# A change to a kernel

A Trainium2 kernel in raw Bass. Each change is traced through the code before it is run; then its result is given, and at the end why.

## The inputs

From the reference program:

~~~python
kernel_name = 'mk_metaformer_d2_conv_nchw256_r4_e6bd26'
~~~

The reference program's inputs, by name, type and shape:

~~~text
x: float32 [8, 64, 32, 32]
L0_conv_Wq: float32 [128, 64]
L0_conv_bq: float32 [128]
L0_conv_Wk: float32 [16, 64]
L0_conv_bk: float32 [16]
L0_conv_Wv: float32 [16, 64]
L0_conv_bv: float32 [16]
L0_conv_Wout: float32 [64, 128]
L0_conv_bout: float32 [64]
L0_ffn_Wr: float32 [64, 8]
L0_ffn_br: float32 [8]
L0_ffn_W1: float32 [8, 64, 128]
L0_ffn_b1: float32 [8, 128]
L0_ffn_W2: float32 [8, 128, 64]
L0_ffn_b2: float32 [8, 64]
L0_ffn_gamma: float32 [64]
L0_ffn_beta: float32 [64]
L1_conv_weight: float32 [64, 64, 3, 3]
L1_ffn_gate_w: float32 [64, 8]
L1_ffn_gate_b: float32 [8]
L1_ffn_W1: float32 [8, 64, 128]
L1_ffn_b1: float32 [8, 128]
L1_ffn_W2: float32 [8, 128, 64]
L1_ffn_b2: float32 [8, 64]
~~~

## The kernel

This version passes the check below. Parts that the changes do not touch are left out, as marked.

~~~python
from contextlib import ExitStack
import numpy as np
import concourse.bass as bass
from concourse import mybir
F32 = mybir.dt.float32
F32R = mybir.dt.float32r
I32 = mybir.dt.int32
ALU = mybir.AluOpType
ACT = mybir.ActivationFunctionType
X = mybir.AxisListType.X
B, C, H, W = 8, 64, 32, 32
S = H * W
P = 128
TILES = S // P
PAIRS = B // 2
HEADS, KD = 8, 16
E, F = 8, 128
UNITS = 4 * PAIRS
UT_ = 2
HALF = S // 2
# ... lines 21 to 23 left out
K_ID, K_CEN, K_IC, K_HEAD, K_REV, K_PAIR, K_HL = 0, 128, 256, 512, 520, 528, 530
# ... lines 25 to 27 left out
class Steps:
    def __init__(self, eng, sem, base):
        self.eng, self.sem, self.base, self.n = eng, sem, base, 0
    def done(self, instruction):
        instruction.then_inc(self.sem, 1)
        self.n += 1
    def wait(self):
        self.eng.wait_ge(self.sem, self.base + self.n)
def ge(eng, sem, value):
    if not isinstance(value, int) or value > 0:
        eng.wait_ge(sem, value)
# ... lines 39 to 52 left out
    vec=(
        "a_normalise+1 b_probs f_gated9-1 b_first f_gated10-1 b_second b_weights f_gated11-1 a_sum+2 f_gated12-1 "
        "f_gated13-1 a_ss0+2 f_gated14-1 f_gated15-1 a_zn+2 b_residual+1 b_centre+1 f_gated0 f_gated1 b_ss+1 "
        "a_residual+2 f_gated2 f_gated3 b_normalise+1 f_gated4 a_centre+2 f_gated5 f_gated6 a_ss1+2 b_logits+1 "
        "f_gated7 f_gated8"
    ).split(),
# ... lines 59 to 65 left out
ATTENTION_PLAN = dict(
    pool=(
        "qnorm0 rstd2_2-1 qnorm1 ulo2-1 rstd2_3-1 rstd1_0+1 ulo3-1 rstd1_1+1 rstd2_0 qnorm2 ulo0 rstd2_1 qnorm3 "
        "ulo1"
    ).split(),
    pe=(
# ... lines 72 to 78 stand in the diff
        "sum_squares2_1 query_sum3 key_max+1 normalise2_1 query_max1+1 query_sum0+1 key_norm+1 sum_squares2_2 "
        "query_sum1+1 pick_context+1 normalise2_2 block_diagonal+1 set_layer0+1 set_layer1-1 set_conv "
        "sum_squares2_3 sum_squares1_0+2 query_max2+1 normalise2_3 sum_squares1_1+2 normalise1_0+2 set_bq+2 "
        "query_sum2+1"
    ).split(),
    act=(
# ... lines 85 to 91 stand in the diff
def parts_of(plan):
    for token in plan:
        name = token.rstrip("0123456789").rstrip("+-") if "+" in token or "-" in token else token
# ... lines 95 to 99 left out
def periods(eng, plan, parts):
    def image_exists(name, b, ahead):
        return 0 <= b + ahead < B
    assert sorted(parts) == sorted(name for name, _ in parts_of(plan))
    for b in range(-MOST_AHEAD, MOST_AHEAD):
        period(b, b % 2, plan, parts, image_exists)
    with eng.Fori(0, (B - 2 * MOST_AHEAD) // 2) as i:
        for par in range(2):
            period(eng.snap(2 * i + (MOST_AHEAD + par)), par, plan, parts, lambda name, b, ahead: True)
    for b in range(B - MOST_AHEAD, B + MOST_AHEAD):
        period(b, b % 2, plan, parts, image_exists)
def pair_periods(name, parts):
    parts, plan = dict(parts), ATTENTION_PLAN[name]
    assert sorted(parts) == sorted(name for name, _ in parts_of(plan))
    for p in range(-MOST_AHEAD, PAIRS + MOST_AHEAD):
        period(p, p % 2, plan, parts,
               lambda name, p, ahead: p + ahead == 0 or 0 < p + ahead < PAIRS and not name.startswith("set_"))
def largest(vec, steps, p, n, vals, rev, m, eq, rank, q, onehot):
    wide = [p, n, E]
    steps.wait()
    steps.done(vec.tensor_reduce(m, vals, X, ALU.max))
    steps.wait()
    if n == 1:
        steps.done(vec.scalar_tensor_tensor(rank, vals, m, rev.unsqueeze(1), ALU.is_equal, ALU.mult))
    else:
        steps.done(vec.tensor_tensor(eq, vals, m.unsqueeze(2).broadcast_to(wide), ALU.is_equal))
        steps.wait()
        steps.done(vec.tensor_tensor(rank, eq, rev.unsqueeze(1).broadcast_to(wide), ALU.mult))
    steps.wait()
    steps.done(vec.tensor_reduce(q, rank, X, ALU.max))
    steps.wait()
    steps.done(vec.tensor_tensor(onehot, rank, q.unsqueeze(2).broadcast_to(wide), ALU.is_equal))
def without(vec, steps, rest, first, probs):
    steps.wait()
    steps.done(vec.scalar_tensor_tensor(rest, first, -2.0, probs, ALU.mult, ALU.add))
def build(nc, x, consts, wqb, bq2, wkv, bkv, wout, bout2, wr, br, w1a, b1a, w2ta, b2ta, gammab, betab,
          wconv, wcs, gw, gbb, w1b, b1b, w2b, b2b, selb, out):
    ctx = ExitStack()
    with ctx:
        def sb(name, shape, dt=F32):
            return ctx.enter_context(nc.sbuf_tensor(name, shape, dt))
# ... lines 141 to 144 left out
        K = sb("K", [P, K_N])
        ident = K[:, K_ID:K_ID + P]
        cen = K[:, K_CEN:K_CEN + P]
        ic = K[:, K_IC:K_IC + 256]
# ... lines 149 to 154 left out
        ones = sb("ones", [E, P])
# ... lines 156 to 168 left out
        W1A = sb("W1A", [P, E, 2, F], F32R)
        B1A = sb("B1A", [F, E])
        HB = sb("HB", [F, 2, HALF])
# ... lines 172 to 178 stand in the diff
        WC = sb("WC", [P, 3, 5, C], F32R)
        WCS = W1stage[:, 0:5, :].rearrange("p a n -> p (a n)")[:, 0:C * TAPS]
        CSCALE = sb("CSCALE", [P, 1])
# ... lines 182 to 193 left out
        XC = sb("XC", [P, PAIRS, S])
        T = sb("T", [P, B, TILES, C])
        U = sb("U", [P, B, TILES, C])
        UTR = sb("UTR", [P, B, S], F32R)
        XR = T[:, :, :, :].rearrange("p (q i) t c -> p q (i t c)", i=2)
        usum = sb("usum", [P, B, 4])
# ... lines 200 to 205 left out
        KV = sb("KV", [C, S])
# ... lines 207 to 215 left out
        QS = sb("QS", [P, 2, 512])
# ... lines 217 to 219 left out
        SQ2 = sb("SQ2", [P, 2, 4, C])
# ... lines 221 to 224 left out
        pow_half = sb("pow_half", [P, 2 * TILES])
        u8 = sb("u8", [P, E])
        R = sb("R", [E, 32, E])
# ... lines 228 to 240 stand in the diff
        W2S = sb("W2S", [F, 2, C])
        HA = XC[:, 0:2, :]
        ZA, SQA, ZN, ZG = (tiles(XN[:, k // 2, (k % 2) * HALF:(k % 2 + 1) * HALF]) for k in range(4))
# ... lines 244 to 252 left out
        CV = sb("CV", [P, HALF])
# ... lines 254 to 269 left out
        ZC = QS[:, 1, :]
        OUT = W1stage[0:C, :, :].rearrange("p a n -> p (a n)")
        ps = ctx.enter_context(nc.psum_tensor("ps", [P, 8, HALF], F32))
        s = {name: sem(name) for name in (
            "ld_const", "ld_x0", "ld_x", "ld_att", "ld_ffn0", "ld_conv", "ld_ffn1", "ld_w1b", "ld_sel", "memsets", "set_dve", "set_w2",
            "set_woc", "set_bo", "set_wocev", "set_w2ev", "set_b2ev",
            "x", "centred", "sq1", "ss1", "var1", "rstd1", "xn_tok", "xnT", "xn", "kv_ps", "kv", "kmax", "kexp",
# ... lines 277 to 283 stand in the diff
            "b_elo", "b_eT", "b_et", "b_gate", "b_lg", "b_exp", "b_top", "b_cw", "b_cwT", "b_cwt",
            "f_h", "f_gelu", "f_cw", "f_hg", "f_start", "f_w2", "f_out", "f_stored",
        )}
        block = ctx.enter_context(nc.Block())
# ... lines 288 to 293 stand in the diff
            return ap.bitcast(F32)
        SET_BQ, SET_BO, SET_W1A, SET_SIGNS, SET_CONV, SET_W1B, SET_F1 = 3, 5, 7, 9, 11, 13, 20
        LD_ATT, LD_FFN0, LD_FFN1 = 6 * 16, 8 * 16, 5 * 16
        @block.sync
        def _(sp):
# ... lines 299 to 305 left out
            for dst, src in ((WR[:, :], wr), (BR[:, :], br), (W1stage[:, :, :], w1a), (B1A[:, :], b1a),
                             (W2TA[:, :, :], w2ta), (B2TA[:, :], b2ta), (GAMMA[:, :], gammab), (BETA[:, :], betab)):
                sp.dma_start(dst, src).then_inc(s["ld_ffn0"], 16)
# ... lines 309 to 316 left out
            with sp.Fori(0, B) as b:
                sp.wait_ge(s["f_out"], b + 1)
                sp.dma_start(out[bass.ds(b, 1), :, :].rearrange("a c n -> c (a n)"), OUT).then_inc(s["f_stored"], 16)
            sp.wait_ge(s["f_stored"], 16 * B)
        @block.gpsimd
        def _(pool):
            for tile, value in ((pow_half[:, :], -0.5), (ones[:, :], 1.0), (f32(ones_r[:, :]), 1.0),
# ... lines 324 to 329 left out
                def part(p, par):
                    cols = slice(h * TILES, (h + 1) * TILES)
                    rstd(var1[:, cols], rstd1_[:, cols], TILES, 2 * p + h + 1, "var1", "rstd1")
                return part
            def qnorm(g):
                def part(p, par):
                    n = 4 * p + g
                    pool.wait_ge(s["rqsum"], n + 1)
                    q = QS[:, n % 2, :].rearrange("p (g d) -> p g d", d=KD)
                    pool.tensor_tensor(q, q, rqsum[:, n % 2, :].unsqueeze(2).broadcast_to([P, 32, KD]), ALU.mult)\
                        .then_inc(s["qnorm"], 1)
                return part
            def rstd2_(g):
                def part(p, par):
                    n = 4 * p + g
                    rstd(var2[:, n % 2, :], rstd2[:, n % 2, :], 4, n + 1, "var2", "rstd2")
                return part
            def ulo(g):
                def part(p, par):
                    n, k = 4 * p + g, g % 2
                    pool.wait_ge(s["uhi"], n + 1)
                    hi = f32(US[:, k, :, 0, :]).rearrange("p (j b) c -> p b j c", b=2)
                    lo = US[:, k, :, 1, :].rearrange("p (j b) c -> p b j c", b=2)
                    for i in range(2):
                        ins = pool.tensor_tensor(lo[:, i], U[:, 2 * p + i, UT_ * g:UT_ * g + UT_, :], hi[:, i],
                                                 ALU.subtract)
                    ins.then_inc(s["ulo"], 1)
                return part
            pool.wait_ge(s["memsets"], 1)
            pair_periods("pool", [(f"rstd1_{h}", rstd1(h)) for h in range(2)]
                         + [(f"{name}{g}", part(g)) for g in range(4)
# ... lines 361 to 374 stand in the diff
                rstd(varB[:, :], rstdB[:, :], TILES, b + 1, "b_var", "b_rstd")
            periods(pool, PLAN["pool"], dict(
                [("a_rstd0", a_rstd(0)), ("a_rstd1", a_rstd(1)), ("b_rstd", b_rstd)]))
        @block.tensor
        def _(pe):
            mm = pe.matmul
            def centre(h):
                def part(p, par):
# ... lines 383 to 387 left out
                    for t in range(4 * h, 4 * h + 4):
                        ins = mm(SA[:, t * P:(t + 1) * P], XC[:, p, t * P:(t + 1) * P], cen, start=True, stop=True)
                    ins.then_inc(s["centred"], 1)
                return part
            def xn_to_channels(h):
                def part(p, par):
                    pe.wait_ge(s["xn_tok"], 2 * p + h + 1)
                    for t in range(4 * h, 4 * h + 4):
                        ins = pe.transpose(SA[:, t * P:(t + 1) * P], XNT[:, t, :], ident)
                    ins.then_inc(s["xnT"], 1)
                return part
            def keys_values(h):
                def part(p, par):
                    pe.wait_ge(s["xn"], 2 * p + h + 1)
                    if p == 0:
                        pe.wait_ge(s["ld_att"], LD_ATT)
                    mm(ps[0:C, h, :], WKV[:, :], XN[:, p % 2, h * HALF:(h + 1) * HALF], start=True, stop=True)\
                        .then_inc(s["kv_ps"], 1)
                return part
            def kv_to_tokens(p, par):
                pe.wait_ge(s["kexp"], p + 1)
                for t in range(TILES):
                    ins = pe.transpose(SA[:, t * C:(t + 1) * C], KV[:, t * P:(t + 1) * P], ident[0:C, 0:C])
                ins.then_inc(s["kvT_ps"], 1)
            def context(p, par):
                pe.wait_ge(s["kvT"], p + 1)
                for t in range(TILES):
                    ins = mm(ps[0:32, 1, 0:32], KVT[:, t, 0:32], KVT[:, t, 32:64], start=(t == 0), stop=(t == TILES - 1))
                ins.then_inc(s["ctx"], 1)
            def context_turned(p, par):
# ... lines 418 to 420 left out
            def context_out(p, par):
# ... lines 422 to 428 left out
            def queries(g):
                def part(p, par):
# ... lines 431 to 437 left out
                    if n >= 2:
                        pe.wait_ge(s["qsub"], n - 1)
# ... lines 440 to 447 left out
                def part(p, par):
                    n = 4 * p + g
                    pe.wait_ge(s["qnorm"], n + 1)
                    if n >= 1:
                        pe.wait_ge(s["qT"], n)
                    for r in range(4):
                        ins = pe.transpose(ps[:, QT_BANK, r * P:(r + 1) * P], QS[:, n % 2, r * P:(r + 1) * P], ident)
                    ins.then_inc(s["qT_ps"], 1)
                return part
            def residual(g):
                def part(p, par):
# ... lines 459 to 465 left out
                    mm(a, ones_r[:, :], BOR, start=True, stop=False, skip_group_check=True)
                    for j in range(UT_):
                        t = UT_ * g + j
                        ins = mm(a[:, j * 256:(j + 1) * 256], XC[:, p, t * P:(t + 1) * P], ic, start=False, stop=False,
# ... lines 470 to 472 left out
            def attend(g):
                def part(p, par):
# ... lines 475 to 478 left out
                    for r in range(4):
                        ins = mm(a[:, r * P:(r + 1) * P], QT[:, n % 2, r, :], M[:, p % 2, r % 2, :],
# ... lines 481 to 483 left out
            def u_to_channels(g):
                def part(p, par):
# ... lines 486 to 489 left out
                    for r in range(4):
                        ins = pe.transpose(ps[:, UT_BANK, r * P:(r + 1) * P].bitcast(F32R),
# ... lines 492 to 494 left out
            def set_outputs(p, par):
                pe.wait_ge(s["ld_const"], 16)
# ... lines 497 to 503 stand in the diff
                            ("context_out", context_out)]
# ... lines 505 to 517 stand in the diff
            rp.done(mm(r_ps[0:E, 0:E], u8[:, :], WR[:, :], start=True, stop=True))
            pe.wait_ge(s["router_dve"], RD_P1)
            rp.done(mm(r_ps[0:E, 0:E], ones[:, 0:E], R[:, 1, :], start=True, stop=True))
            pe.wait_ge(s["router_dve"], RD_D2)
            rp.done(mm(ps[:, UT_BANK, 0:4 * B], ones[:, :], D2[:, :, :].rearrange("p b k -> p (b k)"),
                       start=True, stop=True))
            pe.wait_ge(s["router_dve"], RD_WD)
# ... lines 525 to 551 stand in the diff
            def a_z_turned(b, par):
                pe.wait_ge(s["a_zc"], b + 1)
                for j in range(4):
                    ins = pe.transpose(ps[:, A_BANK, j * P:(j + 1) * P], ZC[:, j * P:(j + 1) * P], ident)
                ins.then_inc(s["a_zT"], 1)
            def a_vT(h):
                def part(b, par):
                    pe.wait_ge(s["a_vlo"], b + 1)
                    ge(pe, s["a_img"], 2 * b + h)
                    for j in range(4):
                        ins = pe.transpose(ps[:, V_BANK, j * P:(j + 1) * P].bitcast(F32R),
                                           VS[:, 4 * h + j].rearrange("p k c -> p (k c)"), ident_r[:, :])
                    ins.then_inc(s["a_vT"], 1)
                return part
            def b_conv(k):
                def part(b, par):
                    if k == 0:
                        pe.wait_ge(s["a_img"], 2 * b + 2)
                        ge(pe, s["b_cwt"], 2 * b)
                    for r in range(2 * k, 2 * k + 2):
                        for dx in range(3):
                            ins = mm(ps[:, B_BANK, :],
# ... lines 574 to 579 left out
            def b_to_tokens(b, par):
                pe.wait_ge(s["b_cv"], b + 1)
                for j in range(4):
                    ins = pe.transpose(ps[:, B_BANK, j * P:(j + 1) * P], CV[:, j * P:(j + 1) * P], ident)
                ins.then_inc(s["b_cvT"], 1)
            def b_to_channels(h):
                def part(b, par):
                    pe.wait_ge(s["b_elo"], b + 1)
                    if h == 1:
                        pe.wait_ge(s["b_et"], 2 * b + 1)
                    for j in range(4):
                        ins = pe.transpose(ps[:, B_BANK, j * P:(j + 1) * P].bitcast(F32R),
                                           ES[:, 2 * j + h].rearrange("p k c -> p (k c)"), ident_r[:, :])
                    ins.then_inc(s["b_eT"], 1)
# ... lines 594 to 601 left out
                def part(b, par):
                    pe.wait_ge(s["b_cw"], 2 * (b + 1))
                    if h == 1:
                        pe.wait_ge(s["b_cwt"], 2 * b + 1)
                    for j in range(4):
                        ins = pe.transpose(ps[0:32, B_BANK, j * P:(j + 1) * P].bitcast(F32R),
                                           CWS[:, 4 * h + j].rearrange("p k e -> p (k e)"), ident_r[:, :])
                    ins.then_inc(s["b_cwT"], 1)
# ... lines 610 to 613 left out
                def part(b, par):
                    if m == 0:
                        pe.wait_ge(s["b_cwt"], 2 * (b + 1))
                    ge(pe, s["f_gelu"], 16 * b + m - 1)
                    for w in range(2):
                        ins = mm(ps[:, H_BANK[m % 2], :], W1B[:, e, w, :], ET[:, par, c * HALF:(c + 1) * HALF],
                                 start=(w == 0), stop=(w == 1))
                    ins.then_inc(s["f_h"], 1)
# ... lines 622 to 624 left out
                def part(b, par):
                    ge(pe, s["f_hg"], 16 * b + m - 1)
                    mm(ps[:, CW_BANK[m % 2], :], SEL[:, e, :], CWT[:, par, c * HALF:(c + 1) * HALF],
                       start=True, stop=True).then_inc(s["f_cw"], 1)
# ... lines 629 to 639 left out
                def part(b, par):
                    pe.wait_ge(s["f_hg"], 16 * b + 2 * e + 2)
                    for c in range(2):
                        ins = mm(acc[c * C:(c + 1) * C, :], W2B[:, e, :], HG[:, (2 * e + c) % 4, :],
                                 start=False, stop=(e == E - 1), skip_group_check=True)
                    ins.then_inc(s["f_w2"], 1)
# ... lines 646 to 659 left out
        def _(vec):
            vr = vec.tensor_reduce
            tt = vec.tensor_tensor
            st = steps_of(vec, s["set_dve"])
            def split(hi, lo, whole):
                st.done(vec.tensor_copy(hi, whole))
                st.wait()
                st.done(tt(lo, whole, f32(hi), ALU.subtract))
            def bias_rows(rows, src):
# ... lines 669 to 671 left out
                st.wait()
# ... lines 673 to 683 left out
            def set_layer0(p, par):
                vec.wait_ge(s["ld_ffn0"], LD_FFN0)
                split(W1A[:, :, 0, :], W1A[:, :, 1, :], W1stage[:, :, :])
                assert st.n == SET_W1A
            def set_conv(p, par):
                vec.wait_ge(s["ld_conv"], 16)
                st.done(vec.tensor_scalar(WCstage, WCstage, 0.0, 2.0, ALU.is_gt, ALU.mult))
                st.wait()
# ... lines 692 to 697 left out
                st.wait()
                st.done(vec.tensor_scalar(CSCALE[:, :], CSCALE[:, :], 1.0 / (C * TAPS), None, ALU.mult))
                assert st.n == SET_CONV
            def set_layer1(p, par):
# ... lines 702 to 707 left out
                st.wait()
                vec.wait_ge(s["memsets"], 5)
                st.done(vec.tensor_scalar(B2lo[:, :], B2lo[:, :], hlmask[:, 1:2], None, ALU.mult))
                st.wait()
# ... lines 712 to 716 left out
            def variance(ss, var, eps, k, ss_sem, var_sem):
                vec.wait_ge(s[ss_sem], k)
                vec.tensor_scalar(var, ss, 1.0 / C, eps, ALU.mult, ALU.add).then_inc(s[var_sem], 1)
            def order_rows(h):
                def part(p, par):
                    vec.wait_ge(s["ld_x0" if p == 0 else "ld_x"], 16)
                    vec.tensor_copy(XC[:, p, h * HALF:(h + 1) * HALF].rearrange("p (y x) -> p y x", x=W),
                                    XR[:, p, :].rearrange("p (y h x) -> p h y x", h=2, x=W)[:, h])\
                        .then_inc(s["x"], 1)
                return part
            def sum_squares1(h):
                def part(p, par):
                    vec.wait_ge(s["sq1"], 2 * p + h + 1)
                    cols = slice(h * TILES, (h + 1) * TILES)
                    vr(ss1[:, cols], SQ1[:, 4 * h:4 * h + 4, :].rearrange("p t (b c) -> p (t b) c", b=2), X, ALU.add)\
                        .then_inc(s["ss1"], 1)
                    variance(ss1[:, cols], var1[:, cols], LN_C_EPS, 2 * p + h + 1, "ss1", "var1")
                return part
            def normalise1(h):
                def part(p, par):
                    vec.wait_ge(s["rstd1"], 2 * p + h + 1)
                    tt(XNT[:, 4 * h:4 * h + 4, :].rearrange("p t (b c) -> p (t b) c", b=2), tiles(ps[:, h, :]),
                       rstd1_[:, h * TILES:(h + 1) * TILES].unsqueeze(2).broadcast_to([P, TILES, C]), ALU.mult)\
                        .then_inc(s["xn_tok"], 1)
                return part
            def key_max(p, par):
                vec.wait_ge(s["kv"], 2 * p + 2)
                vr(nkmax[:, :], KV[0:32, :], X, ALU.max, negate=True).then_inc(s["kmax"], 1)
            def key_norm(p, par):
# ... lines 746 to 748 left out
                vec.tensor_scalar(r01[:, :], pairmask, rksum[:, 0:1], None, ALU.mult).then_inc(s["rk"], 1)
            def pick_context(p, par):
# ... lines 751 to 753 left out
                vec.tensor_scalar(Z[:, :, :], own[0], r01[:, 0:1], None, ALU.mult).then_inc(s["z"], 1)
# ... lines 755 to 763 left out
            def query_max(g):
                def part(p, par):
# ... lines 766 to 773 left out
                    tt(QS[:, n % 2, :].rearrange("p (g d) -> p g d", d=KD), q,
                       qmax[:, :].unsqueeze(2).broadcast_to([P, 32, KD]), ALU.subtract).then_inc(s["qsub"], 1)
                return part
            def query_sum(g):
                def part(p, par):
                    n = 4 * p + g
                    vec.wait_ge(s["qexp"], n + 1)
                    ge(vec, s["rqsum"], n)
                    vr(qsum[:, :], QS[:, n % 2, :].rearrange("p (g d) -> p g d", d=KD), X, ALU.add)\
                        .then_inc(s["qsum"], 1)
                    vec.wait_ge(s["qsum"], n + 1)
                    vec.reciprocal(rqsum[:, n % 2, :], qsum[:, :]).then_inc(s["rqsum"], 1)
                return part
            def sum_squares2(g):
                def part(p, par):
                    n = 4 * p + g
                    vec.wait_ge(s["sq2"], n + 1)
                    vr(ss2[:, n % 2, :], SQ2[:, n % 2], X, ALU.add).then_inc(s["ss2"], 1)
                    variance(ss2[:, n % 2, :], var2[:, n % 2, :], LN_T_EPS, n + 1, "ss2", "var2")
                return part
            def normalise2(g):
                def part(p, par):
# ... lines 796 to 807 left out
                    vec.tensor_copy(US[:, k, :, 0, :].rearrange("p (j b) c -> p b j c", b=2),
                                    U[:, 2 * p:2 * p + 2, UT_ * g:UT_ * g + UT_, :]).then_inc(s["uhi"], 1)
# ... lines 810 to 820 left out
            vec.wait_ge(s["uT"], UNITS)
            rd.done(vr(u8[:, :], usum[:, :, :], X, ALU.add))
            assert rd.n == RD_U8
            vec.wait_ge(s["router_pe"], 1)
            rd.done(vec.scalar_tensor_tensor(R[:, 0, :], ps[0:E, QT_BANK, 0:E], 1.0 / S, BR[:, :], ALU.mult, ALU.add))
            def softmax(src, dst, m, a_step):
                rd.wait()
                rd.done(vr(RV[:, m], R[:, src, :], X, ALU.max, negate=True))
                vec.wait_ge(s["router_act"], a_step)
                rd.done(vec.reciprocal(RV[:, m + 2], RV[:, m + 1]))
                rd.wait()
# ... lines 832 to 834 left out
            vec.wait_ge(s["router_pe"], 2)
            rd.done(vec.tensor_scalar(R[:, 3, :], ps[0:E, QT_BANK, 0:E], float(S), CAPACITY, ALU.mult, ALU.max))
            rd.done(vec.tensor_scalar(R[:, 5, :], ps[0:E, QT_BANK, 0:E], float(S), CAPACITY, ALU.mult, ALU.is_gt))
            rd.wait()
            rd.done(vec.reciprocal(R[:, 4, :], R[:, 3, :]))
            rd.wait()
            rd.done(vec.tensor_scalar(R[:, 4, :], R[:, 4, :], CAPACITY, -1.0, ALU.mult, ALU.add))
            rd.wait()
            rd.done(tt(R[:, 4, :], R[:, 4, :], R[:, 5, :], ALU.mult))
            rd.wait()
            rd.done(vec.scalar_tensor_tensor(R[:, 6, :], R[:, 4, :], 1.0, R[:, 1, :], ALU.add, ALU.mult))
# ... lines 846 to 851 left out
            rd.wait()
            rd.done(tt(RV[:, 10], RV[:, 6], RV[:, 7], ALU.subtract))
            assert rd.n == RD_DIFF, rd.n
            vec.wait_ge(s["router_act"], 3)
            rd.done(vec.tensor_scalar(RV[:, 9], RV[:, 8], 1.0, None, ALU.add))
            rd.wait()
            rd.done(vec.reciprocal(vals[:, 0:1], RV[:, 9]))
            rd.wait()
            rd.done(tt(vals[:, 1:2], RV[:, 8], vals[:, 0:1], ALU.mult))
            rd.done(vec.tensor_scalar(vals[:, 2:4], Rq[:, :, 0], -1.0, float(E), ALU.mult, ALU.add))
            rd.wait()
            rd.done(tt(D2[:, :, :], vals[:, :].unsqueeze(1).broadcast_to([E, B, 4]),
                       ident[0:E, 0:B].unsqueeze(2).broadcast_to([E, B, 4]), ALU.mult))
            assert rd.n == RD_D2, rd.n
            rd.done(vec.tensor_scalar(R[:, 11, :], R[:, 8, :], vals[:, 0:1], None, ALU.mult))
            rd.wait()
            rd.done(vec.scalar_tensor_tensor(R[:, 12, :], R[:, 10, :], vals[:, 1:2], R[:, 11, :], ALU.mult, ALU.add))
            assert rd.n == RD_WD, rd.n
            vec.wait_ge(s["router_pe"], 3)
            rd.done(vec.tensor_copy(WI[:, :, :].rearrange("p b k -> p (b k)"), ps[:, UT_BANK, 0:4 * B]))
            rd.wait()
            rd.done(vec.tensor_copy(IDX[:, :].rearrange("p (b k) -> p b k", k=2), WI[0:1, :, 2:4]))
            assert rd.n == RD_IDX, rd.n
            vec.wait_ge(s["router_pe"], 4)
# ... lines 876 to 888 stand in the diff
            def paired(bank):
                return bank.rearrange("p (j h c) -> p j h c", h=2, c=C)
            def by_pairs(tile):
                return tile.rearrange("p (h j) c -> p j h c", h=2)
            def split_tokens(whole, parts, b, hi, lo, read):
                ge(vec, s[read], 2 * b)
                vec.tensor_copy(parts[:, :, 0, :], whole[:, :, :]).then_inc(s[hi], 1)
                vec.wait_ge(s[hi], b + 1)
# ... lines 897 to 903 stand in the diff
                    vec.wait_ge(s["a_sq"], 2 * b + k + 1)
                    vr(ssA[:, :], SQA[:, :, :], X, ALU.add).then_inc(s["a_ss"], 1)
                    variance(ssA[:, :], varA[:, :], (LN_T_EPS, LN_C_EPS)[k], 2 * b + k + 1, "a_ss", "a_var")
                return part
            def a_zn(b, par):
                vec.wait_ge(s["a_rstd"], 2 * b + 1)
                tt(ZN[:, :, :], ZA[:, :, :], bcast(rstdA[:, :]), ALU.mult).then_inc(s["a_zn"], 1)
                vec.wait_ge(s["a_zn"], b + 1)
                tt(ZG, ZN, GAMMA[:, :].unsqueeze(1).broadcast_to([P, TILES, C]), ALU.mult).then_inc(s["a_zg"], 1)
            def a_residual(b, par):
                vec.wait_ge(s["a_zg"], b + 1)
                vec.wait_ge(s["t_beta"], b + 1)
                tt(TA[:, :, :], image(T, b), ZG[:, :, :], ALU.add).then_inc(s["a_t"], 1)
            def a_centre(b, par):
                vec.wait_ge(s["a_t"], b + 1)
                vr(sumA[:, :], TA[:, :, :], X, ALU.add).then_inc(s["a_sum"], 1)
                vec.wait_ge(s["a_sum"], b + 1)
                vec.scalar_tensor_tensor(XA[:, :, :], bcast(sumA[:, :]), -1.0 / C, TA[:, :, :], ALU.mult, ALU.add)\
                    .then_inc(s["a_xc"], 1)
            def a_normalise(b, par):
                vec.wait_ge(s["a_rstd"], 2 * b + 2)
                tt(V[:, :, :], XA[:, :, :], bcast(rstdA[:, :]), ALU.mult).then_inc(s["a_v"], 1)
                vec.wait_ge(s["a_v"], b + 1)
                split_tokens(V, VS, b, "a_vhi", "a_vlo", "a_vT")
            def b_residual(b, par):
                vec.wait_ge(s["b_cvT"], b + 1)
                tt(TF[:, par], by_pairs(TA[:, :, :]), paired(ps[:, B_BANK, :]), ALU.add).then_inc(s["b_t"], 1)
            def b_centre(b, par):
                vec.wait_ge(s["b_t"], b + 1)
                vr(sumB[:, :], TF[:, par].rearrange("p j h c -> p (j h) c"), X, ALU.add).then_inc(s["b_sum"], 1)
                vec.wait_ge(s["b_sum"], b + 1)
                vec.scalar_tensor_tensor(XB[:, :, :], bcast(sumB[:, :]), -1.0 / C,
                                         TF[:, par].rearrange("p j h c -> p (j h) c"), ALU.mult, ALU.add)\
                    .then_inc(s["b_xc"], 1)
            def b_sum_squares(b, par):
                vec.wait_ge(s["b_sq"], b + 1)
                vr(ssB[:, :], SQB[:, :, :], X, ALU.add).then_inc(s["b_ss"], 1)
                variance(ssB[:, :], varB[:, :], LN_T_EPS, b + 1, "b_ss", "b_var")
            def b_normalise(b, par):
                vec.wait_ge(s["b_rstd"], b + 1)
                tt(EN[:, :, :], XB[:, :, :], bcast(rstdB[:, :]), ALU.mult).then_inc(s["b_en"], 1)
                vec.wait_ge(s["b_en"], b + 1)
                split_tokens(EN, ES, b, "b_ehi", "b_elo", "b_eT")
            def b_logits(b, par):
# ... lines 948 to 951 left out
                steps.wait()
                steps.done(tt(G[:, 0], G[:, 0], parts[:, 1], ALU.add))
                steps.wait()
                steps.done(vr(gv[:, 0, :], G[:, 0], X, ALU.max))
                steps.wait()
                steps.done(tt(G[:, 1], G[:, 0], gv[:, 0, :].unsqueeze(2).broadcast_to([P, TILES, E]), ALU.subtract))
            def b_probs(b, par):
# ... lines 959 to 961 left out
                steps.wait()
                steps.done(vec.reciprocal(gv[:, 2, :], gv[:, 1, :]))
                steps.wait()
# ... lines 965 to 972 left out
            def b_weights(b, par):
                steps = steps_of(vec, s["b_top"], 16 * b + 14)
                steps.wait()
                steps.done(tt(G[:, 8], G[:, 5], G[:, 7], ALU.add))
                steps.wait()
                steps.done(tt(G[:, 9], G[:, 8], G[:, 2], ALU.mult))
                steps.wait()
# ... lines 980 to 983 left out
                tt(CWS[:, :, 1::2, :], cw, f32(CWS[:, :, 0::2, :]), ALU.subtract).then_inc(s["b_cw"], 1)
            def f_gated(m):
                def part(b, par):
                    vec.wait_ge(s["f_gelu"], 16 * b + m + 1)
                    vec.wait_ge(s["f_cw"], 16 * b + m + 1)
                    ge(vec, s["f_w2"], 8 * b + m // 2 - 1)
                    tt(HG[:, m % 4, :], HB[:, m % 2, :], ps[:, CW_BANK[m % 2], :], ALU.mult).then_inc(s["f_hg"], 1)
# ... lines 991 to 999 left out
        def _(act):
            av = act.activation
            def square1(h):
                def part(p, par):
                    act.wait_ge(s["centred"], 2 * p + h + 1)
                    av(SQ1[:, 4 * h:4 * h + 4, :].rearrange("p t c -> p (t c)"), ps[:, h, :], ACT.Square)\
                        .then_inc(s["sq1"], 1)
                return part
            def channels1(h):
                def part(p, par):
                    act.wait_ge(s["xnT"], 2 * p + h + 1)
                    if p >= 2:
                        act.wait_ge(s["q_ps"], 4 * (p - 2) + 2 * h + 2)
                    av(XN[:, p % 2, h * HALF:(h + 1) * HALF], ps[:, h, :], ACT.Copy).then_inc(s["xn"], 1)
                return part
            def keys_values(h):
                def part(p, par):
                    act.wait_ge(s["kv_ps"], 2 * p + h + 1)
                    if p >= 1:
                        act.wait_ge(s["kvT_ps"], p)
                    av(KV[:, h * HALF:(h + 1) * HALF], ps[0:C, h, :], ACT.Identity, bias=BKV[:, 0:1])\
                        .then_inc(s["kv"], 1)
# ... lines 1022 to 1026 left out
            def tokens_kv(p, par):
                act.wait_ge(s["kvT_ps"], p + 1)
                av(KVT[:, :, :].rearrange("p t c -> p (t c)"), SA[:, 0:TILES * C], ACT.Copy).then_inc(s["kvT"], 1)
            def outputs(p, par):
# ... lines 1031 to 1033 left out
                av(M[:, p % 2].rearrange("p i n -> p (i n)"), ps[:, 1, 0:2 * P], ACT.Copy).then_inc(s["m"], 1)
            def query_exp(g):
                def part(p, par):
                    n = 4 * p + g
                    act.wait_ge(s["qsub"], n + 1)
                    av(QS[:, n % 2, :], QS[:, n % 2, :], ACT.Exp).then_inc(s["qexp"], 1)
                return part
            def query_channels(g):
                def part(p, par):
                    n = 4 * p + g
                    act.wait_ge(s["qT_ps"], n + 1)
                    if n >= 2:
                        act.wait_ge(s["att"], n - 1)
                    av(QT[:, n % 2].rearrange("p r n -> p (r n)"), ps[:, QT_BANK, :], ACT.Copy).then_inc(s["qT"], 1)
                return part
            def residual(g):
                def part(p, par):
# ... lines 1051 to 1055 left out
                    av(SQ2[:, k], ps[:, AT_BANK[k], :].rearrange("p (r x c) -> p r x c", x=2, c=C)[:, :, 1, :],
                       ACT.Square).then_inc(s["sq2"], 1)
                    for i in range(2):
                        ins = av(T[:, 2 * p + i, UT_ * g:UT_ * g + UT_, :], a[:, :, i, 0, :], ACT.Copy)
                    ins.then_inc(s["t_res"], 1)
                return part
            def u_channels(g):
                def part(p, par):
                    n = 4 * p + g
                    act.wait_ge(s["uT_ps"], n + 1)
                    src = ps[:, UT_BANK, :].rearrange("p (j b n) -> p j b n", j=UT_, b=2)
                    for i in range(2):
                        ins = av(UTR[:, 2 * p + i, UT_ * g * P:UT_ * (g + 1) * P].rearrange("p (j n) -> p j n", n=P),
                                 src[:, :, i, :], ACT.Copy, accum_out=usum[:, 2 * p + i, g:g + 1])
                    ins.then_inc(s["uT"], 1)
                return part
# ... lines 1072 to 1086 stand in the diff
            av(R[:, 7, :], R[:, 6, :], ACT.Exp, bias=RV[:, 3], accum_out=RV[:, 4]).then_inc(s["router_act"], 1)
            act.wait_ge(s["router_dve"], RD_DIFF)
            av(RV[:, 8], RV[:, 10], ACT.Exp, scale=-1.0).then_inc(s["router_act"], 1)
            av(gelu_table[:, :], R[:, 1, 0:1], ACT.Gelu)
            def a_select(b, par):
                ge(act, s["a_z_ps"], b)
# ... lines 1093 to 1113 stand in the diff
                    av(SQA[:, :, :], (ZA, XA)[k][:, :, :], ACT.Square).then_inc(s["a_sq"], 1)
                return part
            def a_image(h):
                def part(b, par):
                    act.wait_ge(s["a_vT"], 2 * b + h + 1)
                    if h == 0:
                        ge(act, s["b_conv"], b - 1)
                    av(VP[:, par, h + 1:h + H:2, 1:W + 1],
                       ps[:, V_BANK, :].rearrange("p (y x) -> p y x", x=W), ACT.Copy).then_inc(s["a_img"], 1)
                return part
            def b_scale(b, par):
                act.wait_ge(s["b_conv"], b + 1)
                av(CV[:, :], ps[:, B_BANK, :], ACT.Copy, scale=CSCALE[:, 0:1]).then_inc(s["b_cv"], 1)
            def b_square(b, par):
                act.wait_ge(s["b_xc"], b + 1)
                av(SQB[:, :, :], XB[:, :, :], ACT.Square).then_inc(s["b_sq"], 1)
            def b_channels(h):
                def part(b, par):
                    act.wait_ge(s["b_eT"], 2 * b + h + 1)
                    av(ET[:, par, h * HALF:(h + 1) * HALF], ps[:, B_BANK, :], ACT.Copy).then_inc(s["b_et"], 1)
                return part
            def b_exp(b, par):
                act.wait_ge(s["b_lg"], 4 * b + 4)
                av(G[:, 1], G[:, 1], ACT.Exp).then_inc(s["b_exp"], 1)
            def b_gates_out(h):
                def part(b, par):
                    act.wait_ge(s["b_cwT"], 2 * b + h + 1)
                    av(CWT[:, par, h * HALF:(h + 1) * HALF], ps[0:32, B_BANK, :], ACT.Copy)\
                        .then_inc(s["b_cwt"], 1)
                return part
            def f_gelu(m):
                def part(b, par):
                    act.wait_ge(s["f_h"], 16 * b + m + 1)
                    ge(act, s["f_hg"], 16 * b + m - 1)
                    av(HB[:, m % 2, :], ps[:, H_BANK[m % 2], :], ACT.Gelu, bias=B1B[:, m // 2:m // 2 + 1])\
                        .then_inc(s["f_gelu"], 1)
                return part
            def f_result(b, par):
                act.wait_ge(s["f_w2"], 8 * b + 8)
                ge(act, s["f_stored"], 16 * b)
                for h in range(2):
                    ins = av(OUT.rearrange("p (y h x) -> p h y x", h=2, x=W)[:, h],
                             ps[h * C:(h + 1) * C, ACC_BANK, :].rearrange("p (y x) -> p y x", x=W), ACT.Copy)
                ins.then_inc(s["f_out"], 1)
            act.wait_ge(s["set_w2ev"], 1)
            act.wait_ge(s["router_dve"], RD_IDX)
            periods(act, PLAN["act"], dict(
                [(f"f_gelu{m}", f_gelu(m)) for m in range(SLOTS)]
                    + [("f_result", f_result), ("a_z_copy", a_z_copy)]
                    + [("a_select", a_select)]
                    + [(f"a_hidden{n}", a_gelu(n)) for n in range(4)]
# ... lines 1165 to 1170 left out
RD_MAX2 = 12
RD_DIFF = RD_MAX2 + 2 + 4 + 1 + 4 + 1
RD_D2 = RD_DIFF + 5
# ... lines 1174 to 1181 stand in the diff
    c = eye - np.float32(1.0 / C)
    k[:, K_ID:K_ID + P] = np.eye(P)
    for i in range(2):
# ... lines 1185 to 1197 left out
def kernel(**inputs):
# ... lines 1199 to 1220 left out
    arrays = dict(
        x=a["x"].reshape(B, C, S), consts=k, wqb=wqb, bq2=bq2, wkv=wkv, bkv=bkv, wout=a["L0_conv_Wout"],
# ... lines 1223 to 1239 left out
~~~

## The check

Each version is built for the chip and then run in the instruction-level simulator with its race detector on. The run must end, and the outputs must be finite and agree with the reference within bounds. A version can fail by a data race, a semaphore race, a deadlock, NaN or inf, wrong values, a read of memory that it has not written, or a refusal by the build. The simulator fills memory that was never written with NaN and refuses most reads of bytes that still belong to an earlier tile.

## Change 1, to the kernel above

~~~diff
--- before.py
+++ after.py
@@ -72,7 +72,7 @@
         "set_outputs+1 residual0 attend0 q_to_channels1 residual1 u_to_channels2-1 xn_to_channels0+1 attend1 "
         "queries0+1 xn_to_channels1+1 u_to_channels3-1 keys_values0+1 q_to_channels2 keys_values1+1 residual2 "
         "attend2 queries1+1 u_to_channels0 q_to_channels3 residual3 kv_to_tokens+1 queries2+1 context+1 "
-        "queries3+1 context_turned+1 attend3 centre0+2 context_out+1 u_to_channels1 q_to_channels0+1 centre1+2"
+        "queries3+1 context_turned+1 set_second-3 attend3 centre0+2 context_out+1 u_to_channels1 q_to_channels0+1 centre1+2"
     ).split(),
     vec=(
         "sum_squares2_0 normalise1_1+1 query_max3 order_rows0+2 normalise2_0 set_bo+1 order_rows1+2 query_max0+1 "
@@ -85,7 +85,7 @@
         "channels1_1+1 query_channels2 keys_values0+1 keys_values1+1 u_channels3-1 residual2 query_exp0+1 "
         "key_exp+1 query_channels3 query_exp1+1 tokens_kv+1 set_outputs+1 square1_0+2 u_channels0 residual3 "
         "outputs+1 u_channels1 query_channels0+1 square1_1+2 query_exp2+1 residual0+1 query_channels1+1 "
-        "channels1_0+2 u_channels2 residual1+1 query_exp3+1"
+        "channels1_0+2 u_channels2 residual1+1 set_second-3 query_exp3+1"
     ).split(),
 )
 MOST_AHEAD = 2
@@ -172,7 +172,7 @@
         W2TA = HB[0:C, :, :].rearrange("p a (e f) -> p (a e) f", f=F)
         W2A = sb("W2A", [F, E, C])
         B2TA = sb("B2TA", [C, E])
-        B2A = sb("B2A", [E, C])
+        B2A = sb("B2A", [E, 2, C])
         GAMMA = sb("GAMMA", [P, C])
         BETA = sb("BETA", [P, C])
         WCstage = W1stage[:, 0:5, :].rearrange("p a n -> p (a n)")[:, 0:TAPS * C].rearrange("p (t c) -> p t c", c=C)
@@ -228,13 +228,11 @@
         RV = sb("RV", [E, 16, 1])
         Rq = sb("Rq", [E, 2, 1])
         vals = sb("vals", [E, 4])
-        D1 = KV[0:E, 0:B * C].rearrange("p (b c) -> p b c", c=C)
         D2 = sb("D2", [E, B, 4])
         wdT = sb("wdT", [E, E])
-        b2row = sb("b2row", [E, C])
+        B2C = sb("B2C", [P, B])
         WI = sb("WI", [P, B, 4])
         IDX = sb("IDX", [1, B * 2], I32)
-        B2A_b = SQ2[:, :, :, :].rearrange("p k r c -> p (k r) c")
         gelu_table = sb("gelu_table", [E, 1])
         W1S = sb("W1S", [P, 2, 2, F], F32R)
         B1S = sb("B1S", [F, 2])
@@ -277,7 +275,7 @@
             "rk", "kvT_ps", "kvT", "ctx", "z", "ctxT", "bd", "m_ps", "m",
             "q_ps", "qmax", "qsub", "qexp", "qsum", "rqsum", "qnorm", "qT_ps", "qT", "at_open", "att", "t_res", "sq2",
             "ss2", "var2", "rstd2", "u", "uhi", "ulo", "uT_ps", "uT",
-            "router_dve", "router_pe", "router_act", "u_biased", "t_beta",
+            "router_dve", "router_pe", "router_act", "t_beta",
             "a_sel", "a_h", "a_gelu", "a_z_ps", "a_zc", "a_zT", "a_z", "a_sq", "a_ss", "a_var", "a_rstd", "a_zn", "a_zg", "a_t",
             "a_sum", "a_xc", "a_v", "a_vhi", "a_vlo", "a_vT", "a_img",
             "b_conv", "b_cv", "b_cvT", "b_t", "b_sum", "b_xc", "b_sq", "b_ss", "b_var", "b_rstd", "b_en", "b_ehi",
@@ -288,6 +286,10 @@
         SA = ps[:, 0:2, :].rearrange("p a n -> p (a n)")
         Q_BANK, QT_BANK, AT_BANK, UT_BANK = (2, 3), 4, (5, 6), 7
         A_BANK, B_BANK, V_BANK, H_BANK, CW_BANK, ACC_BANK = 0, 1, 2, (3, 4), (5, 6), 7
+        def early(b):
+            return isinstance(b, int) and b < MOST_AHEAD
+        def a_bank(n, b):
+            return (H_BANK + CW_BANK)[n] if early(b) else A_BANK
         def image(tile, b):
             return tile[:, bass.ds(b, 1), :, :].rearrange("p a t c -> p (a t) c")
         def f32(ap):
@@ -361,14 +363,10 @@
                             for name, part in (("qnorm", qnorm), ("rstd2_", rstd2_), ("ulo", ulo))])
             pool.wait_ge(s["ld_ffn0"], LD_FFN0)
             pool.wait_ge(s["t_res"], UNITS)
+            pool.wait_ge(s["router_dve"], RD_IDX)
             with pool.Fori(0, B) as b:
                 pool.tensor_tensor(image(T, b), image(T, b), BETA[:, :].unsqueeze(1).broadcast_to([P, TILES, C]),
                                    ALU.add).then_inc(s["t_beta"], 1)
-            pool.wait_ge(s["router_dve"], RD_B2)
-            with pool.Fori(0, B) as b:
-                pool.tensor_tensor(image(U, b), image(U, b),
-                                   B2A_b[:, bass.ds(b, 1), :].broadcast_to([P, TILES, C]),
-                                   ALU.add).then_inc(s["u_biased"], 1)
             def a_rstd(k):
                 return lambda b, par: rstd(varA[:, :], rstdA[:, :], TILES, 2 * b + k + 1, "a_var", "a_rstd")
             def b_rstd(b, par):
@@ -497,7 +495,14 @@
                 pe.wait_ge(s["ld_att"], LD_ATT)
                 mm(ps[:, 6, 0:P], WOUT[:, :], ic[0:C, 0:P], start=True, stop=True).then_inc(s["set_woc"], 1)
                 mm(ps[0:C, 7, 0:P], BOUT2[:, :], ic[0:C, 0:P], start=True, stop=True).then_inc(s["set_bo"], 1)
-            pair_periods("pe", [("set_outputs", set_outputs)] + [(f"{name}{h}", part(h)) for h in range(2) for name, part in (
+            def set_second(p, par):
+                pe.wait_ge(s["ld_ffn0"], LD_FFN0)
+                pe.wait_ge(s["qsub"], UNITS)
+                for e in range(E):
+                    ins = mm(ps[:, Q_BANK[0], e * C:(e + 1) * C], W2TA[:, e, :], ic[0:C, C:P], start=True, stop=True)
+                ins.then_inc(s["set_w2"], 1)
+                mm(ps[0:E, Q_BANK[1], 0:C], B2TA[:, :], ic[0:C, C:P], start=True, stop=True).then_inc(s["set_w2"], 1)
+            pair_periods("pe", [("set_second", set_second), ("set_outputs", set_outputs)] + [(f"{name}{h}", part(h)) for h in range(2) for name, part in (
                                     ("centre", centre), ("xn_to_channels", xn_to_channels),
                                     ("keys_values", keys_values))]
                          + [("kv_to_tokens", kv_to_tokens), ("context", context), ("context_turned", context_turned),
@@ -505,13 +510,7 @@
                          + [(f"{name}{g}", part(g)) for g in range(4) for name, part in (
                              ("queries", queries), ("q_to_channels", q_to_channels), ("residual", residual),
                              ("attend", attend), ("u_to_channels", u_to_channels))])
-            pe.wait_ge(s["ld_ffn0"], LD_FFN0)
             pe.wait_ge(s["qT"], UNITS)
-            pe.wait_ge(s["qsub"], UNITS)
-            for e in range(E):
-                ins = mm(ps[:, Q_BANK[0], e * C:(e + 1) * C], W2TA[:, e, :], ic[0:C, C:P], start=True, stop=True)
-            ins.then_inc(s["set_w2"], 1)
-            mm(ps[0:E, Q_BANK[1], 0:C], B2TA[:, :], ic[0:C, C:P], start=True, stop=True).then_inc(s["set_w2"], 1)
             rp = steps_of(pe, s["router_pe"])
             r_ps = ps[:, QT_BANK, :]
             pe.wait_ge(s["router_dve"], RD_U8)
@@ -525,27 +524,32 @@
             rp.done(pe.transpose(r_ps[0:E, 0:E], R[:, 12, :], ident[0:E, 0:E]))
             pe.wait_ge(s["router_dve"], RD_WDT)
             pe.wait_ge(s["set_b2ev"], 1)
-            rp.done(mm(r_ps[0:E, 0:C], wdT[:, :], B2A[:, :], start=True, stop=True))
-            pe.wait_ge(s["router_dve"], RD_D1)
-            rp.done(mm(r_ps[:, :], ones[:, :], D1[:, :, :].rearrange("p b c -> p (b c)"), start=True, stop=True))
+            rp.done(mm(ps[:, UT_BANK, 0:B], B2A[:, :, :].rearrange("p h c -> p (h c)"), wdT[:, :], start=True, stop=True))
             def a_hidden(n):
                 def part(b, par):
                     k, c = n // 2, n % 2
-                    if n == 0:
-                        pe.wait_ge(s["a_sel"], 2 * (b + 1))
+                    if c == 0:
+                        pe.wait_ge(s["a_sel"], 4 * b + 2 * k + 1)
+                    if early(b):
+                        ge(pe, s["a_gelu"], 4 * (b - 1) + n + 1)
+                    elif n == 0:
                         ge(pe, s["a_z"], b)
                     else:
                         pe.wait_ge(s["a_gelu"], 4 * b + n)
                     for w in range(2):
-                        ins = mm(ps[:, A_BANK, :], W1S[:, k, w, :],
+                        ins = mm(ps[:, a_bank(n, b), :], W1S[:, k, w, :],
                                  UTR[:, bass.ds(b, 1), c * HALF:(c + 1) * HALF].rearrange("p a n -> p (a n)"),
                                  start=(w == 0), stop=(w == 1))
                     ins.then_inc(s["a_h"], 1)
                 return part
             def a_output(b, par):
-                pe.wait_ge(s["a_gelu"], 4 * b + 4)
+                ge(pe, s["a_z"], b)
+                if not early(b):
+                    pe.wait_ge(s["a_gelu"], 4 * b + 4)
                 for k in range(2):
+                    pe.wait_ge(s["a_sel"], 4 * b + 2 * k + 2)
                     for c in range(2):
+                        pe.wait_ge(s["a_gelu"], 4 * b + 2 * k + c + 1)
                         ins = mm(ps[c * C:(c + 1) * C, A_BANK, :], W2S[:, k, :], HA[:, k, c * HALF:(c + 1) * HALF],
                                  start=(k == 0), stop=(k == 1), skip_group_check=True)
                 ins.then_inc(s["a_z_ps"], 1)
@@ -876,13 +880,7 @@
             rd.done(vec.tensor_copy(wdT[:, :], ps[0:E, QT_BANK, 0:E]))
             assert rd.n == RD_WDT, rd.n
             vec.wait_ge(s["router_pe"], 5)
-            rd.done(vec.tensor_copy(b2row[:, :], ps[0:E, QT_BANK, 0:C]))
-            rd.wait()
-            rd.done(tt(D1[:, :, :], b2row[:, :].unsqueeze(1).broadcast_to([E, B, C]),
-                       ident[0:E, 0:B].unsqueeze(2).broadcast_to([E, B, C]), ALU.mult))
-            assert rd.n == RD_D1, rd.n
-            vec.wait_ge(s["router_pe"], 6)
-            rd.done(vec.tensor_copy(B2A_b[:, :, :].rearrange("p b c -> p (b c)"), ps[:, QT_BANK, :]))
+            rd.done(vec.tensor_copy(B2C[:, :], ps[:, UT_BANK, 0:B]))
             assert rd.n == RD_B2, rd.n
             def bcast(col):
                 return col.unsqueeze(2).broadcast_to([P, TILES, C])
@@ -897,7 +895,6 @@
                 tt(parts[:, :, 1, :], whole[:, :, :], f32(parts[:, :, 0, :]), ALU.subtract).then_inc(s[lo], 1)
             def a_sum(b, par):
                 vec.wait_ge(s["a_zT"], b + 1)
-                vec.wait_ge(s["u_biased"], b + 1)
                 tt(by_pairs(ZA), paired(ps[:, A_BANK, :]), by_pairs(image(U, b)), ALU.add).then_inc(s["a_z"], 1)
             def a_sum_squares(k):
                 def part(b, par):
@@ -1072,15 +1069,18 @@
             def set_outputs(p, par):
                 act.wait_ge(s["set_woc"], 1)
                 av(WOC[:, :], ps[:, 6, 0:P], ACT.Copy).then_inc(s["set_wocev"], 1)
-            pair_periods("act", [("set_outputs", set_outputs)] + [(f"{name}{h}", part(h)) for h in range(2) for name, part in (
+            def set_second(p, par):
+                act.wait_ge(s["set_w2"], 2)
+                av(W2A[:, :, :].rearrange("p e c -> p (e c)"), ps[:, Q_BANK[0], :], ACT.Copy).then_inc(s["set_w2ev"], 1)
+                for h in range(2):
+                    ins = av(B2A[:, h, :], ps[0:E, Q_BANK[1], 0:C], ACT.Copy)
+                ins.then_inc(s["set_b2ev"], 1)
+            pair_periods("act", [("set_second", set_second), ("set_outputs", set_outputs)] + [(f"{name}{h}", part(h)) for h in range(2) for name, part in (
                                      ("square1_", square1), ("channels1_", channels1), ("keys_values", keys_values))]
                          + [("key_exp", key_exp), ("tokens_kv", tokens_kv), ("outputs", outputs)]
                          + [(f"{name}{g}", part(g)) for g in range(4) for name, part in (
                              ("query_exp", query_exp), ("query_channels", query_channels), ("residual", residual),
                              ("u_channels", u_channels))])
-            act.wait_ge(s["set_w2"], 2)
-            av(W2A[:, :, :].rearrange("p e c -> p (e c)"), ps[:, Q_BANK[0], :], ACT.Copy).then_inc(s["set_w2ev"], 1)
-            av(B2A[:, :], ps[0:E, Q_BANK[1], 0:C], ACT.Copy).then_inc(s["set_b2ev"], 1)
             act.wait_ge(s["router_dve"], RD_MAX1)
             av(R[:, 1, :], R[:, 0, :], ACT.Exp, bias=RV[:, 0], accum_out=RV[:, 1]).then_inc(s["router_act"], 1)
             act.wait_ge(s["router_dve"], RD_MAX2)
@@ -1093,21 +1093,24 @@
                 for k in range(2):
                     e = act.value_load(IDX[0:1, bass.ds(2 * b + k, 1)], min_val=0, max_val=E - 1)
                     av(W1S[:, k], f32(W1A[:, bass.ds(e, 1), :, :]).rearrange("p a k f -> p (a k) f"), ACT.Copy)
-                    av(B1S[:, k:k + 1], B1A[:, bass.ds(e, 1)], ACT.Copy)
+                    av(B1S[:, k:k + 1], B1A[:, bass.ds(e, 1)], ACT.Copy).then_inc(s["a_sel"], 1)
                     av(W2S[:, k, :], W2A[:, bass.ds(e, 1), :].rearrange("p a c -> p (a c)"), ACT.Copy,
                        scale=WI[:, bass.ds(b, 1), k:k + 1].rearrange("p a k -> p (a k)")).then_inc(s["a_sel"], 1)
             def a_gelu(n):
                 def part(b, par):
                     k, c = n // 2, n % 2
                     if n == 0:
-                        act.wait_ge(s["a_sel"], 2 * (b + 1))
+                        act.wait_ge(s["a_sel"], 4 * (b + 1))
                     act.wait_ge(s["a_h"], 4 * b + n + 1)
-                    av(HA[:, k, c * HALF:(c + 1) * HALF], ps[:, A_BANK, :], ACT.Gelu, bias=B1S[:, k:k + 1])\
+                    av(HA[:, k, c * HALF:(c + 1) * HALF], ps[:, a_bank(n, b), :], ACT.Gelu, bias=B1S[:, k:k + 1])\
                         .then_inc(s["a_gelu"], 1)
                 return part
             def a_z_copy(b, par):
                 act.wait_ge(s["a_z_ps"], b + 1)
-                av(ZC, ps[:, A_BANK, :], ACT.Copy).then_inc(s["a_zc"], 1)
+                if early(b):
+                    act.wait_ge(s["router_dve"], RD_B2)
+                bias = B2C[:, bass.ds(b, 1)]
+                av(ZC, ps[:, A_BANK, :], ACT.Identity, bias=bias).then_inc(s["a_zc"], 1)
             def a_square(k):
                 def part(b, par):
                     act.wait_ge(s[("a_z", "a_xc")[k]], b + 1)
@@ -1174,8 +1177,7 @@
 RD_WD = RD_D2 + 2
 RD_IDX = RD_WD + 2
 RD_WDT = RD_IDX + 1
-RD_D1 = RD_WDT + 2
-RD_B2 = RD_D1 + 1
+RD_B2 = RD_WDT + 1
 def constants():
     k = np.zeros((P, K_N), np.float32)
     eye = np.eye(C, dtype=np.float32)
~~~

### Trace

1. The hunks, in order.
 - PE plan: adds `set_second-3` before `attend3`. Act plan: adds `set_second-3` after `residual1+1`.
 - `B2A` grows to [E, 2, C]. `D1`, `b2row` and the alias `B2A_b` go, and `B2C` [P, B] arrives.
 - Semaphore `u_biased` goes. `early` and `a_bank` select banks 3, 4, 5, 6 for images 0 and 1.
 - Pool: waits `RD_IDX` before the BETA loop, and the U bias loop goes.
 - PE: W2/B2 matmuls (banks 2, 3) move into `set_second`. The b2 product goes to bank 7 with swapped operands. `a_hidden` and `a_output` get new waits.
 - Vector: one copy into `B2C`. `a_sum` loses its `u_biased` wait.
 - Act: evacuation moves into `set_second`. `a_sel` counts four per image. `a_z_copy` gains a bias. `RD_B2 = RD_WDT + 1`.

2. Does `set_second-3` run exactly once? The rule admits `p + ahead == 0`, so p = 3. The range is `range(-2, 6)`, which contains 3. At p = 4 or 5, p + ahead is 1 or 2, refused by `not name.startswith("set_")`. The printed name rule turns the token into `set_second`, matching both part lists. Once per engine. The body of `period` is left out.

3. Can PE block in `set_second`? It waits `ld_ffn0` and `qsub` >= 16. The ffn0 loads are also awaited by vector's `set_layer0+1` in period -1, so they have finished. `qsub` 16 comes from vector `query_max3`, period 3. PE has already passed `q_to_channels3` of pair 3, which waits `qnorm` 16, and that follows `rqsum`, `qsum`, `qexp` and `qsub` 16. No new stall.

4. Can Act block? In period 3 Act runs `u_channels2` before its `set_second`. That needs PE `u_to_channels2-1` in period 4. PE's path there passes `set_second`, `attend3` and `u_to_channels1`, none of which waits for Act's new part. Act then finds `set_w2` = 2. No cycle.

5. Are banks 2 and 3 free? Queries write them and `query_max` reads them. `qsub` 16 closes the last read, and no query exists for pair 4. `W2TA` lies in `HB`, whose printed writer `f_gelu` comes much later. `W2A` and `B2A` are separate buffers.

6. The b2 product. Old: lhsT `wdT` [E,E], rhs `B2A` [E,C], out[b,c] = sum over e of wdT[e,b]·B2A[e,c]. New: lhsT is B2A as [8,128], rhs `wdT` [8,8], out [128,8] with out[h·64+c, b] equal to the same sum. Both halves of `B2A` are written by the two-trip loop before `set_b2ev`, which increments on the second; ScalarE is strict FIFO. PE waits `set_b2ev` 1.

7. Does bank 7 conflict? The last reader there is vector's `WI` copy. PE waits `RD_WDT`, later than that. Counts: `rp` marks are u8 1, sum 2, D2 3, transpose 4, product 5, and vector waits 5. `rd` goes from `RD_WDT` to +1, so the assert holds.

8. Who next writes bank 7? `ACC_BANK` = 7 for image 0. Could it overtake the `B2C` copy? Those parts belong to image 0's f phase, period 0 by the vector plan. PE's `a_z_turned` of image 0 comes earlier and waits `a_zc`, which Act raises only after `RD_B2`. PE's plan is left out, but the f phase needs this chain.

9. Is the bias in the right place? Bank 0 holds partition c·64+channel for half c of the tokens, so the doubled column fits both halves. Transposition then gives tokens with the bias in each. The old code added the same row to every token of U, and `a_sum` adds U. The sum agrees. UTR was made from the unbiased U in both versions.

10. Is `ACT.Identity, bias=B2C[:, bass.ds(b, 1)]` legal? It is a [128,1] operand on SBUF. `keys_values` uses Identity with a column bias, and `a_select` uses a dynamic column as scale. The Trainium skill (ScalarE: Activation LUTs) gives scale and bias as immediates or [128,1] pointer operands. For images 0 and 1 the wait is explicit. Image 2 onward comes later on the same engine, after that wait.

11. `a_sel` counts. Image b: B1S of k=0 gives 4b+1, W2S gives 4b+2, then 4b+3 and 4b+4. W1S[:, k] precedes B1S[:, k] on the FIFO, so the waits 4b+1 and 4b+3 cover W1S of 0 and 1. `a_output` waits 4b+2 and 4b+4 for W2S. `a_gelu` n=0 waits 4b+4. For b=0: 1, 3, 2, 4, 4. For b=7: 29, 31, 30, 32, 32. Act alone increments.

12. Is W1S overwritten while in use? `a_select(b)` waits `a_z_ps` >= b, raised by the last matmul of `a_output(b-1)`. PE matmuls complete in order, so the hidden matmuls are done too.

13. HA: image 1's hidden matmuls no longer wait for `a_z` 1. Could `a_gelu(1,0)` overwrite HA while `a_output(0)` reads it? `a_gelu(1,0)` needs `a_sel` 8, and `a_select(1)` first waited `a_z_ps` 1. Closed there.

14. Early banks. Image 0: `a_gelu` targets are -3..0, so no wait. Bank 3 was last read by Act's B2A copy, and PE has waited `set_b2ev`. Bank 4 was last read by vector's wdT copy, covered by `RD_WDT`. Banks 5 and 6 were read by Act's residual and vector's normalise2; the latter leads to `ulo`, which leads to the transposes. Act's reads precede the `a_sel` increment on a FIFO engine. Image 1: targets are 1, 2, 3, 4, each the Gelu that read the same bank.

15. Hand-over of banks 3 to 6 to the f phase. `f_cw` with m=0, b=0 has no effective wait of its own (`ge` of -1). What holds it behind `a_gelu(1,2)` reading bank 5? `a_output(1)` on PE waits `a_gelu` 5 to 8, and belongs to period -1 if ahead is +2, as vector's `a_sum+2` shows. The f phase of image 0 sits at period 0 in the vector plan. PE's own tokens are left out; an `f` part at +1 before `a_output` would break it, and nothing printed shows one. Images 2 onward use bank 0.

16. Bank 0. Early `a_output(1)` waits `a_z` 1, so `a_sum(0)` has read the transposed data. At image 2, `a_hidden` n=0 waits `a_z` 2, and later n wait for each Gelu. `a_output` also waits 4b+4 before its first write, so bank 0's last Gelu read is over.

17. The removed `u_biased`. `a_sum` now reads U as vector wrote it; the router's `uT` wait is behind `ulo`, `uhi` and U, so the bytes are visible. Pool's new `RD_IDX` wait needs nothing from pool's later code, since the router runs on vector, PE and Act. `t_beta` still covers T.

18. Space: `b2row` frees 256 bytes per partition, `B2A` adds 256 and `B2C` 32. Growth is small.

19. Weighing. No fault follows from a printed line. The riskiest new access is early hidden matmuls in banks 3 to 6 against Act's readers and the f phase. It is closed by `ge(pe, s["a_gelu"], 4 * (b - 1) + n + 1)` and by `a_output`'s `a_gelu` waits, with the PE plan's order unseen. The forecast is a pass.

Verdict before the run: it passes the check (chance of passing: 85 in 100).

### Result

The version passed the check. It also gave the right result on a Trainium2 chip.

## Why change 1 passed

A near version failed with a data race:

~~~text
PsumBankConflict: PSUM bank conflict (core 0): PE WRITE(ps) and the earlier DVE READ(ps) both use PSUM bank 4, partitions 0-31, and nothing orders them: the earlier instruction is DVE instruction #259 and engine PE is only synchronized with DVE instructions through #258.
Prior Instruction I-2917 : DVE TensorCopy wait:S[router_pe]>=5 out=[dt.float32@B2C_set:[[8, 128], [1, 8]]] in=[dt.float32@ps_set+2048:[[4096, 128], [1, 8]]]  update:S[router_dve]++1
[cut]
~~~

From that version to this one:

~~~diff
--- before.py
+++ after.py
@@ -525,5 +525,5 @@
             pe.wait_ge(s["router_dve"], RD_WDT)
             pe.wait_ge(s["set_b2ev"], 1)
-            rp.done(mm(r_ps[:, 0:B], B2A[:, :, :].rearrange("p h c -> p (h c)"), wdT[:, :], start=True, stop=True))
+            rp.done(mm(ps[:, UT_BANK, 0:B], B2A[:, :, :].rearrange("p h c -> p (h c)"), wdT[:, :], start=True, stop=True))
             def a_hidden(n):
                 def part(b, par):
@@ -545,4 +545,6 @@
             def a_output(b, par):
                 ge(pe, s["a_z"], b)
+                if not early(b):
+                    pe.wait_ge(s["a_gelu"], 4 * b + 4)
                 for k in range(2):
                     pe.wait_ge(s["a_sel"], 4 * b + 2 * k + 2)
@@ -879,5 +881,5 @@
             assert rd.n == RD_WDT, rd.n
             vec.wait_ge(s["router_pe"], 5)
-            rd.done(vec.tensor_copy(B2C[:, :], ps[:, QT_BANK, 0:B]))
+            rd.done(vec.tensor_copy(B2C[:, :], ps[:, UT_BANK, 0:B]))
             assert rd.n == RD_B2, rd.n
             def bcast(col):
~~~

The rule, from the message, is that two engines may not touch one PSUM bank and the same partitions unordered. The Trainium skill (PSUM) agrees per bank and quadrant.

The tightest place is bank 4. It is `QT_BANK` for the router and, through `a_bank(1, 0)`, the target of image 0's hidden matmul n=1. That matmul's `ge` target is 4·(0−1)+1+1 = −2, so it waits for no Gelu. Bank 4 is safe because its last vector read is the `wdT` copy, and PE has waited `RD_WDT`.

In the near version the b2 product went to `r_ps[:, 0:B]` and was copied to `B2C` from `ps[:, QT_BANK, 0:B]`, also bank 4. The message names that copy, DVE #259, waiting `router_pe` >= 5, and says PE is synchronized only through #258. That is likely the `wdT` copy. The PE write is not identified in the message; it is likely image 0's n=1 hidden matmul.

The diff has a second difference, which this message does not concern: for images 2 onward `a_output` now waits `a_gelu` >= 4b+4 before its first matmul. Without it, that matmul waits only for `a_gelu` 4b+1, and could write bank 0 while Gelu n=3 still has to read it.

Here product and copy use `UT_BANK`, bank 7. PE's `a_z_turned` waits `a_zc`, which Act raises after `RD_B2`, so the accumulation in bank 7 is ordered behind the copy if it follows that transpose; PE's plan for it is left out.

The trace in hindsight. Step 14 decided it: bank 4 was last read by the `wdT` copy, "covered by `RD_WDT`", with steps 7 and 8 placing the `B2C` read in bank 7. Recounted: image 0 targets −3 to 0, image 1 targets 1 to 4, `a_sel` 4 per image, five `router_pe` increments. Steps 8 and 15 rested on PE's left-out plan for the order of the f phase, step 14 on the left-out lines of normalise2, step 2 on the left-out body of `period`. The pass settles these orders for the simulator's checker; the chip run shows the right result only.

To carry over. When early work is moved into PSUM banks that a setup phase used, find the last reader of each bank on each other engine and check that the writing engine is ordered behind that very read, by a wait on it or by one that covers it, not only behind the one before it.
